# A change to a kernel

A Trainium2 kernel in Tile for eight cores. Each change is traced through the code before it is run; then its result is given, and at the end why.

## The inputs

From the reference program:

~~~python
kernel_name = 'mk_flamingo_gated_d1_seqx_r4_2eb7bf'
~~~

The reference program's inputs, by name, type and shape, before any split over the cores:

~~~text
x: bfloat16 [16, 256, 512]
ctx_2048: bfloat16 [16, 256, 512]
g_xattn: bfloat16 [1]
g_ffn: bfloat16 [1]
L0_xattn_Wq: bfloat16 [512, 2048]
L0_xattn_Wk: bfloat16 [512, 2048]
L0_xattn_Wv: bfloat16 [512, 2048]
L0_xattn_Wo: bfloat16 [2048, 512]
L0_ffn_w_gate: bfloat16 [2048, 512]
L0_ffn_w_up: bfloat16 [2048, 512]
L0_ffn_w_down: bfloat16 [512, 2048]
L0_ffn_ln_weight: bfloat16 [2048]
~~~

## The kernel

This version passes the check below.

~~~python
import numpy as np
import concourse.bass as bass
import concourse.tile as tile
from concourse import mybir
from concourse.replica_groups import get_cc_xor_peer_info
F32 = mybir.dt.float32
BF16 = mybir.dt.bfloat16
ACT = mybir.ActivationFunctionType
ALU = mybir.AluOpType
AX = mybir.AxisListType
CORES = ("core_a", "core_b", "hbm")
GROUPS = [list(range(8))]
MAGIC = 12582912.0
LN_EPS = 1e-5
Q_EPS = 1e-5
RMS_EPS = 1e-6
P = 128
D = 512
COLS = [[(0, 512)], [(0, 512)], [(0, 256), (256, 512)], [(0, 256), (256, 512)]]
KT = 4
H = 16
HG = 4
NG = 4
NT = 4
I = 2048
R_LO = 1e-10
R_HI = 1e10
SCALE = 1.0 / float(np.sqrt(128.0))
LAT = 0.15
PE, DVE, POOL, ACTE = mybir.EngineType.PE, mybir.EngineType.DVE, mybir.EngineType.Pool, mybir.EngineType.Activation
class Op:
    def __init__(self, name, opts, deps, bufs, emit):
        self.name, self.opts, self.deps, self.bufs, self.emit = name, opts, deps, bufs, emit
        self.start = self.end = self.eng = None
        self.lst = 0.0
        self.succ = []
def plan(ops, sequence, caps, held):
    by = {o.name: o for o in ops}
    for o in ops:
        for d in o.deps:
            by[d].succ.append(o)
    t, due = 0.0, {}
    for n in sequence:
        due[n] = t
        t += by[n].opts[0][1]
    order, seen = [], set()
    def visit(o):
        if o.name not in seen:
            seen.add(o.name)
            for n in o.succ:
                visit(n)
            order.append(o)
    for o in ops:
        visit(o)
    users = {}
    for o in order:
        o.lst = min([due.get(o.name, t + 2.0)] + [n.lst - LAT - o.opts[0][1] for n in o.succ])
        for b in o.bufs:
            users.setdefault(b, []).append(o)
    ring, taken, out = {}, set(held), []
    for b in held:
        ring.setdefault(b[0], []).append(b)
    busy = {}
    todo = sorted(ops, key=lambda o: o.lst)
    def ready(o):
        before = [by[d] for d in o.deps]
        for b in o.bufs:
            r = ring.setdefault(b[0], [])
            if b not in taken and len(r) >= caps[b[0]]:
                before += users[r[-caps[b[0]]]]
        if any(p.start is None for p in before):
            return None
        return max([p.end + LAT for p in before], default=0.0)
    while todo:
        cand = {}
        for o in todo:
            at = ready(o)
            if at is not None:
                for e, d in o.opts:
                    begin = max(at, busy.get(e, 0.0))
                    cand.setdefault(e, []).append((begin, o.lst, begin + d, o, e))
        best = []
        for l in cand.values():
            soon = min(c[0] for c in l) + 0.05
            best.append(min((c for c in l if c[0] <= soon), key=lambda c: c[1]))
        o_begin, _, o_end, o, e = min(best, key=lambda c: (round(c[0], 6), c[2]))
        o.start, o.end, o.eng = o_begin, o_end, e
        busy[e] = o_end
        for b in o.bufs:
            if b not in taken:
                taken.add(b)
                ring[b[0]].append(b)
        todo.remove(o)
        out.append(o)
    return out
def input_shard_spec():
    return {
        "x": (CORES, None, None),
        "ctx_2048": (CORES, None, None),
        "L0_ffn_w_gate": (CORES, None),
        "L0_ffn_w_up": (CORES, None),
        "L0_ffn_w_down": (None, CORES),
    }
def kernel(tc, ins, outs):
    nc = tc.nc
    out = outs[0]
    from contextlib import ExitStack
    with ExitStack() as es:
        es.enter_context(nc.allow_low_precision(reason="bf16 matmul operands"))
        es.enter_context(nc.allow_non_contiguous_dma(reason="weight layouts"))
        pool = lambda name, bufs=1, **k: es.enter_context(tc.tile_pool(name=name, bufs=bufs, **k))
        cst = pool("cst")
        act = pool("act")
        wts = pool("wts")
        sml = pool("sml", bufs=4)
        es_a = ExitStack()
        pool_a = lambda name, bufs=1, **k: es_a.enter_context(tc.tile_pool(name=name, bufs=bufs, **k))
        aact = pool_a("aact")
        awts = pool_a("awts", bufs=2)
        qkv = pool_a("qkv", bufs=2)
        wrk = pool_a("wrk", bufs=2)
        ps = pool("ps", bufs=2, space=bass.MemoryType.PSUM)
        ctx_n = aact.tile([P, NT, D], BF16, name="ctx_n")
        ctx_src = ins["ctx_2048"][:, :, :].rearrange("b (s p) d -> p (b s) d", p=P)
        for t in range(NT):
            nc.sync.dma_start(out=ctx_n[:, t, :], in_=ctx_src[:, t, :])
        x_n = act.tile([P, NT, D], BF16, name="x_n")
        ident = cst.tile([P, P], BF16, name="ident")
        nc.gpsimd.memset(ident[:], 1.0)
        nc.gpsimd.affine_select(out=ident[:], in_=ident[:], pattern=[[-1, P]], compare_op=ALU.is_equal, fill=0.0, base=0, channel_multiplier=1)
        wq, wk, wv = [], [], []
        def load_w(lst, key, g, eng):
            t = awts.tile([P, KT, 512], BF16, name=f"{key}_{g}", tag=key)
            eng.dma_start(out=t[:], in_=ins[key][:, g * 512:(g + 1) * 512].rearrange("(k p) n -> p k n", p=P))
            lst.append(t)
        wk.append(awts.tile([P, KT, 512], BF16, name="L0_xattn_Wk_0", tag="L0_xattn_Wk"))
        for j in range(2):
            nc.sync.dma_start(out=wk[0][:, :, j * 256:(j + 1) * 256], in_=ins["L0_xattn_Wk"][:, j * 256:(j + 1) * 256].rearrange("(k p) n -> p k n", p=P))
        x_src = ins["x"][:, :, :].rearrange("b (s p) d -> p (b s) d", p=P)
        for b in range(2):
            nc.sync.dma_start(out=x_n[:, 2 * b:2 * b + 2, :], in_=x_src[:, 2 * b:2 * b + 2, :])
        load_w(wv, "L0_xattn_Wv", 0, nc.sync)
        load_w(wq, "L0_xattn_Wq", 0, nc.sync)
        wg_s = wrk.tile([P, 3, 1024], BF16, name="w_shard", bufs=1)
        nc.sync.dma_start(out=wg_s[:, 0, :].rearrange("p (a h) -> p a h", a=2), in_=ins["L0_ffn_w_gate"][:, :].rearrange("(a p) h -> p a h", p=P))
        nc.sync.dma_start(out=wg_s[:, 1, :].rearrange("p (a h) -> p a h", a=2), in_=ins["L0_ffn_w_up"][:, :].rearrange("(a p) h -> p a h", p=P))
        nc.sync.dma_start(out=wg_s[:, 2, :].rearrange("p (a i) -> p a i", a=4), in_=ins["L0_ffn_w_down"][:, :].rearrange("(a p) i -> p a i", p=P))
        for g in range(1, NG):
            load_w(wk, "L0_xattn_Wk", g, nc.sync)
            load_w(wq, "L0_xattn_Wq", g, nc.sync)
            load_w(wv, "L0_xattn_Wv", g, nc.sync)
        wo = wts.tile([P, H, D], BF16, name="wo")
        nc.sync.dma_start(out=wo[:], in_=ins["L0_xattn_Wo"][:, :].rearrange("(k p) n -> p k n", p=P))
        lnw = cst.tile([P, I], BF16, name="lnw")
        nc.sync.dma_start(out=lnw[:], in_=ins["L0_ffn_ln_weight"][:].partition_broadcast(P))
        gb = cst.tile([P, 2], BF16, name="gb")
        nc.sync.dma_start(out=gb[:, 0:1], in_=ins["g_xattn"][:].partition_broadcast(P))
        nc.sync.dma_start(out=gb[:, 1:2], in_=ins["g_ffn"][:].partition_broadcast(P))
        ones_b = cst.tile([P, 1], BF16, name="ones_b")
        nc.gpsimd.memset(ones_b[:], 1.0)
        ones_f = cst.tile([P, P], F32, name="ones_f")
        nc.gpsimd.memset(ones_f[:], 1.0)
        nhalf = cst.tile([P, 4], F32, name="nhalf")
        nc.gpsimd.memset(nhalf[:], -0.5)
        magic = cst.tile([P, 1], F32, name="magic")
        nc.gpsimd.memset(magic[:], MAGIC)
        tg = cst.tile([P, 2], F32, name="tg")
        nc.scalar.activation(tg[:], gb[:], ACT.Tanh)
        def rsqrt(dst, var, eps, n):
            nc.gpsimd.tensor_scalar(dst, var, eps, None, op0=ALU.add)
            nc.gpsimd.tensor_tensor(out=dst, in0=dst, in1=nhalf[:, :n], op=ALU.pow)
        warm = cst.tile([P, 512], BF16, name="warm")
        nc.vector.memset(warm[:], 0.0)
        def warm_up(n):
            pw = ps.tile([P, 512], F32, name="sc", tag="sc")
            for _ in range(n):
                nc.tensor.matmul(pw[:], warm[:, 0:P], warm[:], start=True, stop=True)
        ctxT = act.tile([P, KT, 512], BF16, name="ctxT")
        xnT = act.tile([P, KT, 512], BF16, name="xnT")
        def transpose_rows(src, dst, t, eng=None):
            pt = ps.tile([P, 1024], BF16, name="tp", tag="tp")
            for k in range(KT):
                nc.tensor.transpose(pt[:, k * P:(k + 1) * P], src[:, k * P:(k + 1) * P], ident[:])
            if eng is nc.scalar:
                nc.scalar.copy(dst[:, :, t * P:(t + 1) * P], pt[:, :512].rearrange("p (k n) -> p k n", k=KT))
            else:
                nc.vector.tensor_copy(dst[:, :, t * P:(t + 1) * P], pt[:, :512].rearrange("p (k n) -> p k n", k=KT))
        def proj_T(w, src, dst, hh, eng, tag="mm"):
            pm = ps.tile([P, 512], F32, name="mm", tag=tag)
            for k in range(KT):
                nc.tensor.matmul(pm[:], w[:, k, hh * P:(hh + 1) * P], src[:, k, :], start=(k == 0), stop=(k == KT - 1))
            if eng is nc.scalar:
                nc.scalar.copy(dst[:, hh, :], pm[:])
            else:
                nc.vector.tensor_copy(dst[:, hh, :], pm[:])
        def proj_V(w, dst, t, eng, tag="mm"):
            pm = ps.tile([P, 512], F32, name="mm", tag=tag)
            for k in range(KT):
                nc.tensor.matmul(pm[:], ctxT[:, k, t * P:(t + 1) * P], w[:, k, :], start=(k == 0), stop=(k == KT - 1))
            if eng is nc.scalar:
                nc.scalar.copy(dst[:, t, :, 0:P], pm[:].rearrange("p (h n) -> p h n", h=HG))
            else:
                nc.vector.tensor_copy(dst[:, t, :, 0:P], pm[:].rearrange("p (h n) -> p h n", h=HG))
        def group_tiles():
            kT = qkv.tile([P, HG, 512], BF16, name="kT")
            qT = qkv.tile([P, HG, 512], BF16, name="qT")
            vN = qkv.tile([P, NT, HG, 130], BF16, name="vN")
            nc.gpsimd.memset(vN[:, :, :, P:P + 2], 1.0)
            return kT, qT, vN
        cur = group_tiles()
        mv = sml.tile([P, NT, 2], F32, name="mv", bufs=1)
        rs1 = sml.tile([P, NT], F32, name="rs1", bufs=1)
        def ln1_stats(t):
            st = sml.tile([P, 6], F32, name="bnst")
            nc.vector.bn_stats(st[:], x_n[:, t, :])
            nc.vector.bn_aggr(mv[:, t, :], st[:])
        xns = []
        def ln1_apply(t):
            xn = wrk.tile([P, D], BF16, name="xn", bufs=NT)
            nc.vector.tensor_scalar(xn[:], x_n[:, t, :], mv[:, t, 0:1], rs1[:, t:t + 1], op0=ALU.subtract, op1=ALU.mult)
            xns.append(xn)
        with tc.manual_schedule(engines={PE, DVE, ACTE}):
            warm_up(4)
            for t in range(NT):
                transpose_rows(ctx_n[:, t, :], ctxT, t, nc.scalar if t % 2 else nc.vector)
            warm_up(2)
            for hh in range(HG):
                proj_T(wk[0], ctxT, cur[0], hh, nc.scalar)
            for b in range(2):
                for t in (2 * b, 2 * b + 1):
                    ln1_stats(t)
                rsqrt(rs1[:, 2 * b:2 * b + 2], mv[:, 2 * b:2 * b + 2, 1], LN_EPS, 2)
                if b:
                    for t in range(2):
                        ln1_apply(t)
            proj_V(wv[0], cur[2], 0, nc.scalar)
            for t in range(2, NT):
                ln1_apply(t)
            for t in range(NT):
                transpose_rows(xns[t][:], xnT, t)
                if t < 3:
                    proj_V(wv[0], cur[2], t + 1, nc.scalar)
            for hh in range(HG):
                proj_T(wq[0], xnT, cur[1], hh, nc.vector if hh % 2 else nc.scalar)
        oT = act.tile([P, H, 512], BF16, name="oT")
        rz = act.tile([P, H, 2, 2], F32, name="rz")
        def scores(tiles, hh):
            kT, qT, vN = tiles
            res = []
            for b in range(2):
                pscore = ps.tile([P, 2, 256], F32, name="sc", tag="sc")
                for kt in range(2):
                    c = b * 256 + kt * P
                    nc.tensor.matmul(pscore[:, kt, :], kT[:, hh, c:c + P], qT[:, hh, b * 256:(b + 1) * 256], start=True, stop=True)
                pr = wrk.tile([P, 2, 256], BF16, name="pr", bufs=4)
                nc.scalar.activation(pr[:], pscore[:], ACT.Exp, scale=SCALE)
                res.append(pr)
            return res
        def attend(tiles, h, hh, prs, pl=None):
            vN = tiles[2]
            on = (pl or wrk).tile([P, 2, 2, P], BF16, name="on", bufs=3)
            for b in range(2):
                pav = ps.tile([P, 2, 256], F32, name="av", tag="av")
                for qt in range(2):
                    for kt in range(2):
                        nc.tensor.matmul(pav[:, qt, 0:P + 1], prs[b][:, kt, qt * P:(qt + 1) * P], vN[:, b * 2 + kt, hh, 0:P + 1], start=(kt == 0), stop=(kt == 1))
                nc.vector.reciprocal(rz[:, h, b, :], pav[:, :, P])
                nc.vector.tensor_tensor(out=on[:, b, :, :], in0=pav[:, :, 0:P], in1=rz[:, h, b, :].unsqueeze(2).to_broadcast([P, 2, P]), op=ALU.mult)
            return on
        def o_transpose(h, on):
            pt = ps.tile([P, 1024], BF16, name="tp", tag="tp")
            for b in range(2):
                for qt in range(2):
                    nc.tensor.transpose(pt[:, (b * 2 + qt) * P:(b * 2 + qt + 1) * P], on[:, b, qt, :], ident[:])
            nc.vector.tensor_copy(oT[:, h, :], pt[:, 0:512])
        wsum = sml.tile([P, 4], F32, name="wsum", bufs=1)
        wsum_all = cst.tile([P, 8, 4], F32, name="wsum_all")
        wffn = wts.tile([P, 8, 3072], BF16, name="wffn")
        wmine = wrk.tile([P, 3072], BF16, name="wmine", bufs=1)
        wm = cst.tile([P, 4], F32, name="wm")
        def ffn_sums():
            nc.gpsimd.memset(wsum[:], 0.0)
            for j in range(3):
                tc.keep_in_program_order(nc.vector.tensor_reduce(wsum[:, j:j + 1], wg_s[:, j, :], axis=AX.X, op=ALU.add, apply_absolute_value=True))
            with tc.collective(replica_groups=GROUPS, shared_outs=[wsum_all[:]], sems=1) as cc:
                (recv,) = cc.sems
                inc = cc.remote_dma_broadcast_einops(wsum_all[:], wsum[:], remote_sem=recv, repeat="R p f -> S p R f")
                cc.wait_inc(recv, inc, acquire=[wsum_all[:]])
        def ffn_quant():
            pm = ps.tile([P, 512], F32, name="mm", tag="mm")
            nc.tensor.matmul(pm[:, 0:32], ones_f[:], wsum_all[:].rearrange("p r f -> p (r f)"), start=True, stop=True)
            nc.vector.tensor_reduce(wm[:], pm[:, 0:32].rearrange("p (r f) -> p f r", f=4), axis=AX.X, op=ALU.add)
            nc.vector.tensor_scalar(wm[:], wm[:], 1.0 / (I * D), Q_EPS, op0=ALU.mult, op1=ALU.max)
            ws = sml.tile([P, 4], F32, name="ws", bufs=1)
            nc.vector.reciprocal(ws[:], wm[:])
            for j in range(3):
                a = wrk.tile([P, 1024], BF16, name="qa", bufs=1)
                b = wrk.tile([P, 1024], BF16, name="qb", bufs=1)
                tq = wrk.tile([P, 1024], BF16, name="tq", bufs=2)
                nc.vector.tensor_scalar(a[:], wg_s[:, j, :], ws[:, j:j + 1], 0.5, op0=ALU.mult, op1=ALU.is_gt)
                nc.vector.tensor_scalar(b[:], wg_s[:, j, :], ws[:, j:j + 1], -0.5, op0=ALU.mult, op1=ALU.is_lt)
                nc.vector.tensor_tensor(out=tq[:], in0=a[:], in1=b[:], op=ALU.subtract)
                pt = ps.tile([P, 1024], BF16, name="tp", tag="tp")
                if j < 2:
                    for r in range(2):
                        for k in range(KT):
                            nc.tensor.transpose(pt[:, k * 256 + r * P:k * 256 + (r + 1) * P], tq[:, r * 512 + k * P:r * 512 + (k + 1) * P], ident[:])
                else:
                    for it in range(2):
                        for k in range(KT):
                            nc.tensor.transpose(pt[:, it * 512 + k * P:it * 512 + (k + 1) * P], tq[:, k * 256 + it * P:k * 256 + (it + 1) * P], ident[:])
                nc.vector.tensor_copy(wmine[:, j * 1024:(j + 1) * 1024], pt[:])
            with tc.collective(replica_groups=GROUPS, shared_outs=[wffn[:]], sems=1) as cc:
                (recv,) = cc.sems
                inc = cc.remote_dma_broadcast_einops(wffn[:], wmine[:], remote_sem=recv, repeat="R p f -> S p R f")
                cc.wait_inc(recv, inc, acquire=[wffn[:]])
        def wo_mm(pm, t, h0=0, h1=H):
            for h in range(h0, h1):
                nc.tensor.matmul(pm[:], oT[:, h, t * P:(t + 1) * P], wo[:, h, :], start=(h == 0), stop=(h == H - 1))
        pwo = []
        pend_av = None
        pend_ot = None
        for g in range(NG):
            nxt = group_tiles() if g + 1 < NG else None
            for hh in range(HG):
                h = g * HG + hh
                prs = scores(cur, hh)
                if nxt is not None:
                    proj_T(wk[g + 1], ctxT, nxt[0], hh, nc.scalar)
                if pend_av is not None:
                    on = attend(*pend_av)
                    if pend_ot is not None:
                        o_transpose(*pend_ot)
                    pend_ot = (pend_av[1], on)
                pend_av = (cur, h, hh, prs)
                if nxt is not None:
                    proj_T(wq[g + 1], xnT, nxt[1], hh, nc.scalar)
                    proj_V(wv[g + 1], nxt[2], hh, nc.vector)
                else:
                    if hh == 2:
                        pwo += [ps.tile([P, 512], F32, name="mm", tag="mm") for _ in range(2)]
                        wo_mm(pwo[0], 0, 0, 4)
            if g == 0:
                ffn_sums()
            if g == 1:
                ffn_quant()
            cur = nxt
        on = attend(*pend_av)
        chk = sml.tile([P, 64], F32, name="chk", bufs=1)
        cnt = sml.tile([P, 1], F32, name="cnt", bufs=1)
        rzf = rz[:].rearrange("p h b q -> p (h b q)")
        nc.vector.tensor_scalar(chk[:], rzf, R_LO, None, op0=ALU.is_gt)
        nc.vector.scalar_tensor_tensor(chk[:], rzf, R_HI, chk[:], op0=ALU.is_lt, op1=ALU.mult, accum_out=cnt[:])
        o_transpose(*pend_ot)
        wo_mm(pwo[1], 1, 0, 8)
        o_transpose(pend_av[1], on)
        pc = ps.tile([P, 512], F32, name="sc", tag="sc")
        nc.tensor.matmul(pc[:, 0:1], ones_f[:], cnt[:], start=True, stop=True)
        unsafe = sml.tile([P, 1], mybir.dt.int32, name="unsafe", bufs=1)
        nc.vector.tensor_scalar(unsafe[:], pc[:, 0:1], P * 64 - 0.5, None, op0=ALU.is_lt)
        wo_mm(pwo[1], 1, 8, H)
        wo_mm(pwo[0], 0, 4, H)
        es_a.close()
        wrk = pool("wrk2", bufs=2, reuse_waits="tile")
        x1 = act.tile([P, NT, D], F32, name="x1")
        sg = cst.tile([P, NT], F32, name="sg")
        cu = cst.tile([P, NT], F32, name="cu")
        cu2 = cst.tile([P, NT], F32, name="cu2")
        dsc = cst.tile([P, 1], F32, name="dsc")
        nc.vector.tensor_scalar(dsc[:], wm[:, 2:3], tg[:, 1:2], 1.0 / 127.0, op0=ALU.mult, op1=ALU.mult)
        xqT = act.tile([P, KT, 512], BF16, name="xqT")
        def exact_attention():
            with tc.tile_pool(name="slow", bufs=1) as sp:
                for g in range(NG):
                    kT = sp.tile([P, HG, 512], BF16, name="s_kT")
                    qT = sp.tile([P, HG, 512], BF16, name="s_qT")
                    vN = sp.tile([P, NT, HG, 130], BF16, name="s_vN")
                    nc.vector.memset(vN[:, :, :, P:P + 2], 1.0)
                    for key in ("L0_xattn_Wk", "L0_xattn_Wq", "L0_xattn_Wv"):
                        w = sp.tile([P, KT, 512], BF16, name="s_w")
                        nc.sync.dma_start(out=w[:], in_=ins[key][:, g * 512:(g + 1) * 512].rearrange("(k p) n -> p k n", p=P))
                        for hh in range(HG):
                            if key == "L0_xattn_Wk":
                                proj_T(w, ctxT, kT, hh, nc.scalar, "av")
                            elif key == "L0_xattn_Wq":
                                proj_T(w, xnT, qT, hh, nc.vector, "av")
                            else:
                                proj_V(w, vN, hh, nc.vector, "av")
                    for hh in range(HG):
                        prs = []
                        for b in range(2):
                            pscore = ps.tile([P, 2, 256], F32, name="sc", tag="sc")
                            for qt in range(2):
                                c = b * 256 + qt * P
                                nc.tensor.matmul(pscore[:, qt, :], qT[:, hh, c:c + P], kT[:, hh, b * 256:(b + 1) * 256], start=True, stop=True)
                            nb = sml.tile([P, 2], F32, name="nb")
                            nc.vector.tensor_reduce(nb[:], pscore[:], axis=AX.X, op=ALU.max)
                            nc.vector.tensor_scalar(nb[:], nb[:], -SCALE, None, op0=ALU.mult)
                            pq = sp.tile([P, 2, 256], BF16, name="s_pq")
                            for qt in range(2):
                                nc.scalar.activation(pq[:, qt, :], pscore[:, qt, :], ACT.Exp, bias=nb[:, qt:qt + 1], scale=SCALE)
                            pt = ps.tile([P, 1024], BF16, name="tp", tag="tp")
                            for kt in range(2):
                                for qt in range(2):
                                    j = kt * 2 + qt
                                    nc.tensor.transpose(pt[:, j * P:(j + 1) * P], pq[:, qt, kt * P:(kt + 1) * P], ident[:])
                            pr = sp.tile([P, 2, 256], BF16, name=f"s_pr{b}")
                            nc.vector.tensor_copy(pr[:].rearrange("p k q -> p (k q)"), pt[:, 0:512])
                            prs.append(pr)
                        on = attend((kT, qT, vN), g * HG + hh, hh, prs, sp)
                        o_transpose(g * HG + hh, on)
        def x1_evac(pm, t):
            nc.vector.scalar_tensor_tensor(x1[:, t, :], pm[:], tg[:, 0:1], x_n[:, t, :], op0=ALU.mult, op1=ALU.add)
        flag = nc.values_load(unsafe[0:1, 0:1], min_val=0, max_val=1)
        with tc.If(flag != 0):
            exact_attention()
            for t in range(2):
                wo_mm(pwo[t], t)
        out_r = out[:, :, :].rearrange("b s d -> (b s) d").rearrange("(r t p) d -> p r t d", r=8, t=NT)
        yall = act.tile([P, NT, D], BF16, name="yall")
        eng = {DVE: nc.vector, POOL: nc.gpsimd, ACTE: nc.scalar}
        RING = dict(mm=2, sc=2, av=2, tp=2, d=2, qf=4, xq=2, sgb=3, hb=3, zb=2, qb=3, hq=2)
        FORM = dict(
            mm=([P, 512], F32), sc=([P, 512], F32), av=([P, 512], F32), tp=([P, 1024], BF16),
            d=([P, D], F32), qf=([P, 512], F32), xq=([P, D], BF16), sgb=([P, 512], F32), hb=([P, 512], BF16),
            zb=([P, I], BF16), qb=([P, I], BF16), hq=([P, 16, P], BF16),
        )
        tiles = {("mm", ("w", t)): pwo[t] for t in range(2)}
        held = list(tiles)
        small = sml.tile([P, 16, NT], F32, name="small", bufs=1)
        ssq = sml.tile([P, NT, 4], F32, name="ssq", bufs=1)
        zm = sml.tile([P, NT, 4], F32, name="zm", bufs=1)
        bn = sml.tile([P, NT, 6], F32, name="bn2", bufs=1)
        mv2 = sml.tile([P, NT, 2], F32, name="mv2", bufs=1)
        NM, RS, DM, AX_, RA, QS, S1, Z1, R1, CR, YM, RY, Q2, OS = range(14)
        def sv(k, t):
            return small[:, k, t:t + 1]
        def tl(tag, key):
            if (tag, key) not in tiles:
                shape, dt = FORM[tag]
                tiles[tag, key] = (ps if tag in ("mm", "sc", "av", "tp") else wrk).tile(shape, dt, name=tag, tag=tag, bufs=RING[tag])
            return tiles[tag, key]
        ops = []
        def add(name, opts, deps, bufs, emit):
            ops.append(Op(name, opts, list(deps), list(bufs), emit))
        MM, TR = 0.263, 0.066
        def add_wo(t):
            for i in range(4):
                add(f"W{t}{i}", [(PE, 4 * MM)], [f"W{t}{i - 1}"] if i else [], [("av", ("w", t))],
                    lambda e, i=i: wo_mm(tl("av", ("w", t)), t, 4 * i, 4 * i + 4))
        def add_ln2(t):
            w = ("av" if t > 1 else "mm", ("w", t))
            b_d, b_q, b_x, b_t = ("d", t), ("qf", ("l", t)), ("xq", t), ("tp", ("x", t))
            add(f"ev{t}", [(DVE, .663)], [f"W{t}3"] if t > 1 else [], [w], lambda e: x1_evac(tl(*w), t))
            def stats(e):
                nc.vector.bn_stats(bn[:, t, :], x1[:, t, :])
                nc.vector.bn_aggr(mv2[:, t, :], bn[:, t, :])
            add(f"bn{t}", [(DVE, .8)], [f"ev{t}"], [], stats)
            add(f"rs{t}", [(POOL, .85)], [f"bn{t}"], [], lambda e: rsqrt(sv(RS, t), mv2[:, t, 1:2], LN_EPS, 1))
            if t:
                add(f"nm{t}", [(POOL, .175)], [f"bn{t}"], [], lambda e: nc.gpsimd.tensor_scalar(sv(NM, t), mv2[:, t, 0:1], -1.0, None, op0=ALU.mult))
                add(f"d{t}", [(ACTE, .613)], [f"nm{t}"], [b_d], lambda e: nc.scalar.activation(tl(*b_d)[:], x1[:, t, :], ACT.Identity, bias=sv(NM, t), scale=1.0))
            else:
                add(f"d{t}", [(DVE, .396)], [f"bn{t}"], [b_d], lambda e: nc.vector.tensor_scalar(tl(*b_d)[:], x1[:, t, :], mv2[:, t, 0:1], None, op0=ALU.subtract))
            add(f"dm{t}", [(DVE, .602)], [f"d{t}"], [b_d], lambda e: nc.vector.tensor_reduce(sv(DM, t), tl(*b_d)[:], axis=AX.X, op=ALU.max, apply_absolute_value=True))
            def scale(e):
                nc.vector.tensor_scalar(sv(AX_, t), sv(DM, t), sv(RS, t), Q_EPS, op0=ALU.mult, op1=ALU.max)
                nc.vector.reciprocal(sv(RA, t), sv(AX_, t))
                nc.vector.tensor_scalar(sv(QS, t), sv(RA, t), sv(RS, t), 127.0, op0=ALU.mult, op1=ALU.mult)
            add(f"ax{t}", [(DVE, .6)], [f"dm{t}", f"rs{t}"], [], scale)
            add(f"sg{t}", [(POOL, .233)], [f"ax{t}"], [], lambda e: nc.gpsimd.tensor_scalar(sg[:, t:t + 1], sv(AX_, t), wm[:, 0:1], 1.0 / 127.0, op0=ALU.mult, op1=ALU.mult))
            def up_scale(e):
                nc.gpsimd.tensor_scalar(cu[:, t:t + 1], sv(AX_, t), wm[:, 1:2], 1.0 / 127.0, op0=ALU.mult, op1=ALU.mult)
                nc.gpsimd.tensor_scalar(cu2[:, t:t + 1], cu[:, t:t + 1], cu[:, t:t + 1], 1.0 / I, op0=ALU.mult, op1=ALU.mult)
            add(f"cu{t}", [(POOL, .56)], [f"ax{t}"], [], up_scale)
            def scaled(e):
                if e is ACTE:
                    nc.scalar.activation(tl(*b_q)[:], tl(*b_d)[:], ACT.Identity, bias=magic[:], scale=sv(QS, t))
                else:
                    nc.vector.tensor_scalar(tl(*b_q)[:], tl(*b_d)[:], sv(QS, t), MAGIC, op0=ALU.mult, op1=ALU.add)
            add(f"lq{t}", [(DVE, .396)] if t == 0 else [(ACTE, .707), (DVE, .396)], [f"ax{t}"], [b_d, b_q], scaled)
            add(f"xq{t}", [(DVE, .335)], [f"lq{t}"], [b_q, b_x], lambda e: nc.vector.tensor_scalar(tl(*b_x)[:], tl(*b_q)[:], MAGIC, 127.0, op0=ALU.subtract, op1=ALU.min))
            def transposes(e):
                for k in range(KT):
                    nc.tensor.transpose(tl(*b_t)[:, k * P:(k + 1) * P], tl(*b_x)[:, k * P:(k + 1) * P], ident[:])
            add(f"X{t}", [(PE, 4 * TR)], [f"xq{t}"], [b_x, b_t], transposes)
            add(f"Xc{t}", [(DVE, .331)], [f"X{t}"], [b_t], lambda e: nc.vector.tensor_copy(xqT[:, :, t * P:(t + 1) * P], tl(*b_t)[:, :512].rearrange("p (k n) -> p k n", k=KT)))
        def wgu(j, k, c):
            return wffn[:, 2 * c:2 * c + 2, j * 1024 + k * 256:j * 1024 + (k + 1) * 256]
        def add_chunk(t, c):
            b_g, b_u, b_s, b_h, b_z = ("mm", ("g", t, c)), ("sc", ("u", t, c)), ("sgb", (t, c)), ("hb", (t, c)), ("zb", t)
            sl = slice(c * 512, (c + 1) * 512)
            def mms(b, j):
                for k in range(KT):
                    nc.tensor.matmul(tl(*b)[:].rearrange("p (r i) -> p r i", r=2), xqT[:, k, t * P:(t + 1) * P], wgu(j, k, c), start=(k == 0), stop=(k == KT - 1))
            add(f"G{t}{c}", [(PE, 4 * MM)], [f"Xc{t}"], [b_g], lambda e: mms(b_g, 0))
            add(f"U{t}{c}", [(PE, 4 * MM)], [f"Xc{t}"], [b_u], lambda e: mms(b_u, 1))
            add(f"si{t}{c}", [(ACTE, .571)], [f"G{t}{c}", f"sg{t}"], [b_g, b_s], lambda e: nc.scalar.activation(tl(*b_s)[:], tl(*b_g)[:], ACT.Silu, scale=sg[:, t:t + 1]))
            add(f"hb{t}{c}", [(DVE, .602)], [f"si{t}{c}", f"U{t}{c}"], [b_u, b_s, b_h], lambda e: nc.vector.tensor_tensor(out=tl(*b_h)[:], in0=tl(*b_s)[:], in1=tl(*b_u)[:], op=ALU.mult))
            def square(e):
                sq = wrk.tile([P, 512], BF16, name="sq")
                nc.scalar.activation(sq[:], tl(*b_h)[:], ACT.Square, accum_out=ssq[:, t, c:c + 1])
            add(f"sq{t}{c}", [(ACTE, .613)], [f"hb{t}{c}"], [b_h], square)
            add(f"zb{t}{c}", [(DVE, .335)], [f"hb{t}{c}"], [b_h, b_z], lambda e: nc.vector.tensor_tensor(out=tl(*b_z)[:, sl], in0=tl(*b_h)[:], in1=lnw[:, sl], op=ALU.mult))
            add(f"zm{t}{c}", [(DVE, .602)], [f"zb{t}{c}"], [b_z], lambda e: nc.vector.tensor_reduce(zm[:, t, c:c + 1], tl(*b_z)[:, sl], axis=AX.X, op=ALU.max, apply_absolute_value=True))
        def add_row(t):
            b_z, b_b, b_h = ("zb", t), ("qb", t), ("hq", t)
            add(f"s1{t}", [(DVE, .073)], [f"sq{t}{c}" for c in range(4)], [], lambda e: nc.vector.tensor_reduce(sv(S1, t), ssq[:, t, :], axis=AX.X, op=ALU.add))
            add(f"z1{t}", [(DVE, .073)], [f"zm{t}{c}" for c in range(4)], [], lambda e: nc.vector.tensor_reduce(sv(Z1, t), zm[:, t, :], axis=AX.X, op=ALU.max))
            def rms(e):
                nc.gpsimd.tensor_scalar(sv(R1, t), sv(S1, t), cu2[:, t:t + 1], RMS_EPS, op0=ALU.mult, op1=ALU.add)
                nc.gpsimd.tensor_tensor(out=sv(R1, t), in0=sv(R1, t), in1=nhalf[:, 0:1], op=ALU.pow)
                nc.gpsimd.tensor_scalar(sv(CR, t), sv(R1, t), cu[:, t:t + 1], None, op0=ALU.mult)
            add(f"cr{t}", [(POOL, 1.2)], [f"s1{t}", f"cu{t}"], [], rms)
            def scale(e):
                nc.vector.tensor_scalar(sv(YM, t), sv(Z1, t), sv(CR, t), Q_EPS, op0=ALU.mult, op1=ALU.max)
                nc.vector.reciprocal(sv(RY, t), sv(YM, t))
                nc.vector.tensor_scalar(sv(Q2, t), sv(CR, t), sv(RY, t), 127.0, op0=ALU.mult, op1=ALU.mult)
            add(f"q2{t}", [(DVE, .6)], [f"z1{t}", f"cr{t}"], [], scale)
            add(f"os{t}", [(POOL, .257)], [f"q2{t}"], [], lambda e: nc.gpsimd.tensor_scalar(sv(OS, t), sv(YM, t), dsc[:], None, op0=ALU.mult))
            def quant(e, c):
                q = tl("qf", (t, c))
                if e is ACTE:
                    nc.scalar.activation(q[:], tl(*b_z)[:, c * 512:(c + 1) * 512], ACT.Identity, bias=magic[:], scale=sv(Q2, t))
                else:
                    nc.vector.tensor_scalar(q[:], tl(*b_z)[:, c * 512:(c + 1) * 512], sv(Q2, t), MAGIC, op0=ALU.mult, op1=ALU.add)
            def half(e, h):
                for j in range(8):
                    it = h * 8 + j
                    nc.tensor.transpose(tl("tp", (t, h))[:, j * P:(j + 1) * P], tl(*b_b)[:, it * P:(it + 1) * P], ident[:])
            for c in range(4):
                b_q = ("qf", (t, c))
                add(f"qf{t}{c}", [(ACTE, .707), (DVE, .396)], [f"q2{t}"], [b_z, b_q], lambda e, c=c: quant(e, c))
                add(f"qr{t}{c}", [(DVE, .335)], [f"qf{t}{c}"], [b_q, b_b], lambda e, c=c: nc.vector.tensor_scalar(tl(*b_b)[:, c * 512:(c + 1) * 512], tl("qf", (t, c))[:], MAGIC, 127.0, op0=ALU.subtract, op1=ALU.min))
            for h in range(2):
                add(f"T{t}{h}", [(PE, 8 * TR)], [f"qr{t}{2 * h}", f"qr{t}{2 * h + 1}"], [b_b, ("tp", (t, h))], lambda e, h=h: half(e, h))
                add(f"Tc{t}{h}", [(DVE, .598)], [f"T{t}{h}"], [("tp", (t, h)), b_h], lambda e, h=h: nc.vector.tensor_copy(tl(*b_h)[:, h * 8:(h + 1) * 8, :], tl("tp", (t, h))[:].rearrange("p (j n) -> p j n", j=8)))
            def down(e, p, i):
                lo, hi = COLS[t][p]
                for it in range(4 * i, 4 * i + 4):
                    r, a = it // 2, it % 2
                    nc.tensor.matmul(tl("av", (t, p))[:, lo:hi], tl(*b_h)[:, it, :], wffn[:, r, 2048 + a * 512 + lo:2048 + a * 512 + hi], start=(it == 0), stop=(it == 15))
            def store(e, p):
                lo, hi = COLS[t][p]
                nc.vector.scalar_tensor_tensor(yall[:, t, lo:hi], tl("av", (t, p))[:, lo:hi], sv(OS, t), x1[:, t, lo:hi], op0=ALU.mult, op1=ALU.add)
            for p, (lo, hi) in enumerate(COLS[t]):
                for i in range(4):
                    add(f"D{t}{p}{i}", [(PE, 4 * MM * (hi - lo) / 512)], ([f"D{t}{p}{i - 1}"] if i else [f"D{t}{p - 1}3"] if p else []) + [f"Tc{t}{i // 2}"], [b_h, ("av", (t, p))], lambda e, p=p, i=i: down(e, p, i))
                add(f"st{t}{p}", [(DVE, .663 * (hi - lo) / 512)], [f"D{t}{p}3", f"os{t}"], [("av", (t, p))], lambda e, p=p: store(e, p))
        def landing(t):
            return (oT if t < 2 else wo)[:, (t % 2) * 8:(t % 2 + 1) * 8, :]
        def gather(t):
            with tc.collective(replica_groups=GROUPS, shared_outs=[landing(t)], sems=1) as cc:
                (recv,) = cc.sems
                inc = cc.remote_dma_broadcast_einops(landing(t), yall[:, t, :], remote_sem=recv, repeat="R p f -> S p R f")
                cc.wait_inc(recv, inc, acquire=[landing(t)])
            nc.sync.dma_start(out=out_r[:, :, t, :], in_=landing(t))
        add("B0", [(POOL, 1.2)], ["st00"], [], lambda e: gather(0))
        for t in range(2, NT):
            add_wo(t)
        for t in range(NT):
            add_ln2(t)
            for c in range(4):
                add_chunk(t, c)
            add_row(t)
        sequence = []
        for w in "W2 W30 W31 X0 W32 W33 X1 C00123 X2 C10123 X3 C20 T0 C21 D0 C223 C301 T1 C323 D1 T2 D2 T3 D3".split():
            t = w[1]
            if w[0] == "W":
                sequence += [w] if w[2:] else [w + str(i) for i in range(4)]
            elif w[0] == "C":
                sequence += [g + t + c for c in w[2:] for g in "GU"]
            elif w[0] == "T":
                sequence += [w + "0", w + "1"]
            elif w[0] == "D":
                sequence += [f"{w}{p}{i}" for p in range(len(COLS[int(t)])) for i in range(4)]
            else:
                sequence.append(w)
        with tc.manual_schedule(engines={PE, DVE, ACTE, POOL}):
            silu_table = sml.tile([P, 1], F32, name="silu_table", bufs=1)
            nc.scalar.activation(silu_table[:], magic[:], ACT.Silu)
            for o in plan(ops, sequence, RING, held):
                o.emit(o.eng)
        pieces = [(t, lo, hi) for t in range(1, NT) for lo, hi in COLS[t]]
        with tc.collective(replica_groups=GROUPS, shared_outs=[landing(t) for t in range(1, NT)], sems=len(pieces)) as cc:
            cc.wait_entry_barrier(synchronizes=[])
            for arm in tc.SwitchCoreId([mybir.EngineType.Pool, mybir.EngineType.SP], n=128):
                rank = arm.logical % 8
                if rank:
                    to = get_cc_xor_peer_info(arm.logical, rank, node_id_4=arm.node_id_4)
                    for (t, lo, hi), sem in zip(pieces, cc.sems):
                        cc.remote_dma(landing(t)[:, rank, lo:hi], yall[:, t, lo:hi], remote_sem=sem, pid=to.peer_pid, routing_id=to.peer_routing_id, dma_engine_mask=to.peer_dma_mask)
                else:
                    for (t, lo, hi), sem in zip(pieces, cc.sems):
                        n = 0
                        for k in range(1, 8):
                            fr = get_cc_xor_peer_info(arm.logical + k, k, node_id_4=arm.node_id_4)
                            n += bin(fr.peer_dma_mask).count("1")
                        cc.wait_inc(sem, n, acquire=[landing(t)[:, 1:8, lo:hi]])
                        nc.sync.dma_start(out=out_r[:, 0, t, lo:hi], in_=yall[:, t, lo:hi])
                        nc.sync.dma_start(out=out_r[:, 1:8, t, lo:hi], in_=landing(t)[:, 1:8, lo:hi])
~~~

## The check

Each version is built for the chip and then run in the instruction-level simulator with its race detector on. The run must end, and the outputs must be finite and agree with the reference within bounds. A version can fail by a data race, a semaphore race, a deadlock, NaN or inf, wrong values, a read of memory that it has not written, or a refusal by the build. The simulator fills memory that was never written with NaN and refuses most reads of bytes that still belong to an earlier tile. Tile gives a tile its slot at its first write; tiles of one tag take their slots in the order in which the code first writes them, while other ready work may be reordered; a deadlock over slots is found when the kernel is built.

## Change 1, to the kernel above

~~~diff
--- before.py
+++ after.py
@@ -43,6 +43,8 @@
     for n in sequence:
         due[n] = t
         t += by[n].opts[0][1]
+        if n[0] == "D" and n[-1] == "3":
+            due["st" + n[1:3]] = t + 0.5
     order, seen = [], set()
     def visit(o):
         if o.name not in seen:
@@ -549,13 +551,13 @@
                 add(f"st{t}{p}", [(DVE, .663 * (hi - lo) / 512)], [f"D{t}{p}3", f"os{t}"], [("av", (t, p))], lambda e, p=p: store(e, p))
         def landing(t):
             return (oT if t < 2 else wo)[:, (t % 2) * 8:(t % 2 + 1) * 8, :]
+        pieces = [(t, lo, hi) for t in range(1, NT) for lo, hi in COLS[t]]
+        cc = es.enter_context(tc.collective(replica_groups=GROUPS, shared_outs=[oT[:], wo[:]], sems=1 + len(pieces)))
         def gather(t):
-            with tc.collective(replica_groups=GROUPS, shared_outs=[landing(t)], sems=1) as cc:
-                (recv,) = cc.sems
-                inc = cc.remote_dma_broadcast_einops(landing(t), yall[:, t, :], remote_sem=recv, repeat="R p f -> S p R f")
-                cc.wait_inc(recv, inc, acquire=[landing(t)])
+            inc = cc.remote_dma_broadcast_einops(landing(t), yall[:, t, :], remote_sem=cc.sems[0], repeat="R p f -> S p R f")
+            cc.wait_inc(cc.sems[0], inc, acquire=[landing(t)])
             nc.sync.dma_start(out=out_r[:, :, t, :], in_=landing(t))
-        add("B0", [(POOL, 1.2)], ["st00"], [], lambda e: gather(0))
+        add("B0", [(POOL, .2)], ["st00"], [], lambda e: gather(0))
         for t in range(2, NT):
             add_wo(t)
         for t in range(NT):
@@ -581,21 +583,18 @@
             nc.scalar.activation(silu_table[:], magic[:], ACT.Silu)
             for o in plan(ops, sequence, RING, held):
                 o.emit(o.eng)
-        pieces = [(t, lo, hi) for t in range(1, NT) for lo, hi in COLS[t]]
-        with tc.collective(replica_groups=GROUPS, shared_outs=[landing(t) for t in range(1, NT)], sems=len(pieces)) as cc:
-            cc.wait_entry_barrier(synchronizes=[])
-            for arm in tc.SwitchCoreId([mybir.EngineType.Pool, mybir.EngineType.SP], n=128):
-                rank = arm.logical % 8
+        cc.wait_entry_barrier(synchronizes=[])
+        for arm in tc.SwitchCoreId([POOL, mybir.EngineType.SP], n=128):
+            rank = arm.logical % 8
+            for (t, lo, hi), sem in zip(pieces, cc.sems[1:]):
                 if rank:
                     to = get_cc_xor_peer_info(arm.logical, rank, node_id_4=arm.node_id_4)
-                    for (t, lo, hi), sem in zip(pieces, cc.sems):
-                        cc.remote_dma(landing(t)[:, rank, lo:hi], yall[:, t, lo:hi], remote_sem=sem, pid=to.peer_pid, routing_id=to.peer_routing_id, dma_engine_mask=to.peer_dma_mask)
+                    cc.remote_dma(landing(t)[:, rank, lo:hi], yall[:, t, lo:hi], remote_sem=sem, pid=to.peer_pid, routing_id=to.peer_routing_id, dma_engine_mask=to.peer_dma_mask)
                 else:
-                    for (t, lo, hi), sem in zip(pieces, cc.sems):
-                        n = 0
-                        for k in range(1, 8):
-                            fr = get_cc_xor_peer_info(arm.logical + k, k, node_id_4=arm.node_id_4)
-                            n += bin(fr.peer_dma_mask).count("1")
-                        cc.wait_inc(sem, n, acquire=[landing(t)[:, 1:8, lo:hi]])
-                        nc.sync.dma_start(out=out_r[:, 0, t, lo:hi], in_=yall[:, t, lo:hi])
-                        nc.sync.dma_start(out=out_r[:, 1:8, t, lo:hi], in_=landing(t)[:, 1:8, lo:hi])
+                    n = 0
+                    for k in range(1, 8):
+                        fr = get_cc_xor_peer_info(arm.logical + k, k, node_id_4=arm.node_id_4)
+                        n += bin(fr.peer_dma_mask).count("1")
+                    cc.wait_inc(sem, n, acquire=[landing(t)[:, 1:8, lo:hi]])
+                    nc.sync.dma_start(out=out_r[:, 0, t, lo:hi], in_=yall[:, t, lo:hi])
+                    nc.sync.dma_start(out=out_r[:, 1:8, t, lo:hi], in_=landing(t)[:, 1:8, lo:hi])
~~~

### Trace

1. Hunks in order.
 - `plan`: `due["st" + n[1:3]] = t + 0.5` for sequence names starting with "D" and ending in "3". It touches host-side sort keys only.
 - `pieces` moves up, and one collective is opened with `es.enter_context(...)`, `shared_outs=[oT[:], wo[:]]`, `sems=1 + len(pieces)`. It touches the whole tiles `oT` and `wo`.
 - `gather` loses its own collective and uses `cc.sems[0]`. It touches `landing(0)` and `yall[:, 0, :]`.
 - `B0` is costed at .2 in place of 1.2.
 - The closing collective goes. `cc.wait_entry_barrier` and the switch now use the hoisted `cc`, with `cc.sems[1:]`, and the piece loop sits outside `if rank`.

2. The `due` keys. Sequence names for down steps are `D{t}{p}{i}`. "D003" gives "st00", "D213" gives "st21", and the last, "D313", gives "st31". Each is an op created by `add(f"st{t}{p}", ...)`. Only `due.get(o.name, ...)` reads them, so no missing key is looked up. Stores get an earlier `lst`, and the list order may change, but `ready` still demands every dependency and every earlier user of the ring slot that an op takes. Can the greedy loop get stuck on ring "av"? Its keys are ("w",2), ("w",3), then the (t,p) pairs. The D steps of one t are chained, and a claimed slot's remaining users wait only on work upstream of them. The change does not add a dependency, so no new cycle arises here.

3. Semaphores. `COLS` gives t=1 one piece, t=2 two and t=3 two, so `len(pieces)` is 5 and `sems` is 6. `cc.sems[0]` serves the broadcast, and `cc.sems[1:]` zips with five pieces one to one. Could an increment for one piece satisfy another's wait? Piece (1,0,512) uses index 1, (2,0,256) index 2, and (3,256,512) index 5, each waited once for the count summed over k = 1..7. Sender and receiver arms use the same pairing. The swap of `if rank` with the loop leaves each arm with the same five sends or five waits, in the same order. The semaphore question closes on the distinct indices.

4. Landing ranges. `landing(0)` is `oT[:, 0:8, :]`, `landing(1)` is `oT[:, 8:16, :]`, `landing(2)` is `wo[:, 0:8, :]` and `landing(3)` is `wo[:, 8:16, :]`. Shape [128, 8, 512] matches `R p f -> S p R f` for eight cores. The hoisted `shared_outs` cover all four, so no remote write falls outside the declared memory. No new tile appears, so no space sum changes.

5. What does the entry protect? A core must not write a peer's `oT` or `wo` until that peer has finished using them. In the passing code the collective for t=0 is entered inside `gather(0)`, that is, when B0 is emitted, and the one for t=1..3 after the whole plan. Ready signals traced at those points follow the readers already traced.

6. Who reads `oT` and `wo` after the new entry point? `add_wo(t)` is called for t=2 and t=3 and emits `wo_mm(tl("av", ("w", t)), t, 4 * i, 4 * i + 4)`. That issues `nc.tensor.matmul(pm[:], oT[:, h, t * P:(t + 1) * P], wo[:, h, :], ...)`. First trip W20 reads `oT[:, 0:4, 256:384]` and `wo[:, 0:4, :]`. Middle trip W30 reads `oT[:, 0:4, 384:512]`. Last, W33 reads `oT[:, 12:16, 384:512]` and `wo[:, 12:16, :]`. That is 32 matmuls, all emitted by `o.emit(o.eng)`, after `cc = es.enter_context(...)`. The earlier readers, `wo_mm(pwo[0], ...)`, `wo_mm(pwo[1], ...)` and the `tc.If` branch, come before the entry and are covered.

7. Can the entry still wait for W20..W33? Dependencies come from the access history, and a signal traced at the entry can depend only on accesses traced before it. The drop of B0 from 1.2 to .2 fits the entry work having left B0 for the hoisted spot. The body of `tc.collective` is not printed; should the signals instead be traced at the first remote write inside B0, they would follow the W steps. The printed lines place the declaration before them.

8. Follow the signal at the entry. Core A tells its peers that `oT` and `wo` are free, then starts W20. Core B passes its barrier, and after its own st00 runs `cc.remote_dma_broadcast_einops(landing(t), yall[:, t, :], ...)`, which writes A's `oT[:, rB, 0:512]`. This covers columns 256:512 of head rB, exactly what A's W2 and W3 read for h = rB. Is there a chain from A's W33 to B's write? B's st00 depends on B's D003, B's os0 and B's own rows. The earlier exchange of `wffn` finished before A's W steps. The broadcast needs A's entry signal and nothing later from A. In time, B's st00 comes long after W33 on equal cores, but the cores share no event there, and elapsed time is no order. The Trainium skill describes engines as independent processors synchronised only through semaphores, and unsynchronised concurrent access to one memory as a real hazard.

9. The final sends have the same gap. `cc.wait_entry_barrier(synchronizes=[])` now refers to the entry made before the plan, so it brings no signal that A's W3 reads of `wo[:, 8:16, :]` are over before B writes `landing(3)[:, rank, lo:hi]`. Rank 0's waits on pieces order only the receiver's reads after the arrivals, not the arrivals after the receiver's older reads. The removed closing collective took that second fresh entry with it.

10. Other places. `gather(0)` waits on `cc.sems[0]` with `acquire=[landing(t)]` before `nc.sync.dma_start`, so the store to `out_r` follows the data. `yall` pieces are written by `st` ops before the switch. The explicit `wait_entry_barrier` after a broadcast in the same collective may be refused or may be a no-op; the printed lines do not settle it.

11. Weighing. The met fault is the remote write into `oT`/`wo` against the W2/W3 reads, present on every schedule if the ready signals belong to the entry. A builder refusal of local reads of shared memory, or a late signal that would let it pass, stays possible. The forecast is a data race.

Verdict before the run: it fails with a data race (chance of passing: 24 in 100).

### Result

The version failed with a data race.

~~~text
concourse.bass_interp.WorkerRaceCondition: Worker process crashed during simulation: 1 (exit code 1), 3 (exit code 1), 4 (exit code 1), 5 (exit code 1), 6 (exit code 1), 7 (exit code 1), 8 (exit code 1)
Worker 1 raised bass_rust.RaceCondition: Multi-core race on oT_343: prior op issued by core 0, current op issued by core 1 (detected on core 0)
WRITE(oT_343) without proper synchronization with prior op READ(oT_343) which is core 0 PE instruction #1089, but this WRITE is only synchronized with core 0 PE instructions through #1086.
Prior Instruction I-5206 :  PE Ldweights in=[dt.bfloat16@oT_343_set+768:[[8192, 128], [1, 128]]] tile_size=(128, 128) tile_position=(0, 0)  layer=timed_kernel
Current Instruction I-2865 :  PL RemoteDMABroadcastHostgenTriggerAnt wait:S[monotonic_255]>=R[Pool_monotonic_255_cnt] out=[dt.bfloat16@oT_343_set:[[8192, 128], [1, 4096]]] in=[dt.bfloat16@yall_2424_set:[[2048, 128], [1, 512]]] contiguous_bytes=1024 remote_sem=103 remote_sem_name=collective_2_88 local_sem_update=SyncUpdate(sync_type='semaphore', id=122, ant_name='DMAHOSTGEN1_88', update_mode='sem-add-imm', update_value=16, update_reg=None) src_stride_d=0 src_stride_i=262144 src_stride_j=0 dst_stride_s=1024 dst_stride_i=262144 dst_stride_j=0 dim_i=128 dim_j=1 dst_shared=False cce=0 cce_dtype=0 r [cut]
Prior Instruction Traceback:
File "kernel.py", line 585, in kernel
o.emit(o.eng)
File "kernel.py", line 452, in <lambda>
lambda e, i=i: wo_mm(tl("av", ("w", t)), t, 4 * i, 4 * i + 4))
File "kernel.py", line 321, in wo_mm
nc.tensor.matmul(pm[:], oT[:, h, t * P:(t + 1) * P], wo[:, h, :], start=(h == 0), stop=(h == H - 1))
Current Instruction Traceback:
File "kernel.py", line 58
~~~

## Trying a fix

Step 8 found this: core 1's broadcast writes `oT_343` while core 0's PE #1089 loads offset 768, head 1 for t=2 in W20; ordering reaches #1086 only. The hoisted entry must follow all W2/W3 reads, which also covers step 9's `wo` writes.

~~~diff
--- before.py
+++ after.py
@@ -447,12 +447,8 @@
             ops.append(Op(name, opts, list(deps), list(bufs), emit))
         MM, TR = 0.263, 0.066
-        def add_wo(t):
-            for i in range(4):
-                add(f"W{t}{i}", [(PE, 4 * MM)], [f"W{t}{i - 1}"] if i else [], [("av", ("w", t))],
-                    lambda e, i=i: wo_mm(tl("av", ("w", t)), t, 4 * i, 4 * i + 4))
         def add_ln2(t):
             w = ("av" if t > 1 else "mm", ("w", t))
             b_d, b_q, b_x, b_t = ("d", t), ("qf", ("l", t)), ("xq", t), ("tp", ("x", t))
-            add(f"ev{t}", [(DVE, .663)], [f"W{t}3"] if t > 1 else [], [w], lambda e: x1_evac(tl(*w), t))
+            add(f"ev{t}", [(DVE, .663)], [], [w], lambda e: x1_evac(tl(*w), t))
             def stats(e):
                 nc.vector.bn_stats(bn[:, t, :], x1[:, t, :])
@@ -553,4 +549,7 @@
             return (oT if t < 2 else wo)[:, (t % 2) * 8:(t % 2 + 1) * 8, :]
         pieces = [(t, lo, hi) for t in range(1, NT) for lo, hi in COLS[t]]
+        for t in range(2, NT):
+            wo_mm(tl("av", ("w", t)), t)
+            held.append(("av", ("w", t)))
         cc = es.enter_context(tc.collective(replica_groups=GROUPS, shared_outs=[oT[:], wo[:]], sems=1 + len(pieces)))
         def gather(t):
@@ -559,6 +558,4 @@
             nc.sync.dma_start(out=out_r[:, :, t, :], in_=landing(t))
         add("B0", [(POOL, .2)], ["st00"], [], lambda e: gather(0))
-        for t in range(2, NT):
-            add_wo(t)
         for t in range(NT):
             add_ln2(t)
@@ -567,9 +564,7 @@
             add_row(t)
         sequence = []
-        for w in "W2 W30 W31 X0 W32 W33 X1 C00123 X2 C10123 X3 C20 T0 C21 D0 C223 C301 T1 C323 D1 T2 D2 T3 D3".split():
+        for w in "X0 X1 C00123 X2 C10123 X3 C20 T0 C21 D0 C223 C301 T1 C323 D1 T2 D2 T3 D3".split():
             t = w[1]
-            if w[0] == "W":
-                sequence += [w] if w[2:] else [w + str(i) for i in range(4)]
-            elif w[0] == "C":
+            if w[0] == "C":
                 sequence += [g + t + c for c in w[2:] for g in "GU"]
             elif w[0] == "T":
~~~

All 32 matmuls on `oT` and `wo` for t=2 and t=3 are now traced before the entry, so every peer's ready signal follows them. The two `av` tiles are held in the planner, whose ring of 2 frees them after `ev2` and `ev3`; no space is added. Risks are an altered planned order and a second fault around the single long collective, such as the late `wait_entry_barrier`. The ordering argument outweighs these. Chance of passing: 77 in 100.

The patched version passed the check.

The run confirms that placing the W2 and W3 matmuls before the entry removes the race; the patched version was not run on a chip. This cures the fault and keeps the single hoisted collective. It gives up the planned mix of W30 to W33 with X0 on TensorE. The risk named for the late `wait_entry_barrier` did not show. The `wo` half, not reported before, is mended by the same lines, which no run tested alone.

## Why change 1 failed

The deciding rule comes from the message: a remote write must be synchronized with the receiver's earlier reads. An entry traced too early gives no such order, because its ready signal covers only accesses traced before it; the patched run bears this out.

In the first kernel, `gather` opened its own collective at B0, and the closing collective was opened after the whole plan.

On a chip, with equal cores, the sender's own long path to st00 likely leaves those reads far behind, though no semaphore states it.

The trace in hindsight. Steps 6 and 8 decided it and hold on the reported pair. One false wording is in step 10: "`gather(0)` waits on `cc.sems[0]`". `cc.wait_inc` itself holds no engine here; this core's later reads and writes of the buffer in `acquire=[landing(t)]` wait, so the conclusion about the store stands. Step 8's "The earlier exchange of `wffn` finished before A's W steps" is given there without a ground: the W steps do not read `wffn`. The conclusion there stands, because A's part in that exchange does not wait for W33.

Step 7 rested on the unprinted body of `tc.collective`; the results show that the signal belongs to the entry. Of step 10's doubt about `wait_entry_barrier` after a broadcast, the patched version, which keeps it, settles that it is not refused; whether it is a no-op is not shown. Step 9's gap for the final sends was not reported; the patched version does not have it, since its one entry follows the W2 and W3 matmuls.

To carry over. When a collective is opened earlier than before, list every local read or write of its `shared_outs` traced after the new opening that a peer's write must not overtake, and check that each is ordered before that write, by the ready signal or by another chain of semaphores.
